# A change to a kernel

A Trainium2 kernel in raw Bass. Each change is traced through the code before it is run; then its result is given, and at the end why.

## The inputs

From the reference program:

~~~python
kernel_name = 'mk_gnn_preln_d2_gnn_r32_7ccac9'
~~~

The reference program's inputs, by name, type and shape:

~~~text
x: float32 [3125, 256]
src: int32 [50000]
dst: int32 [50000]
edge_attr_64: float32 [50000, 64]
edge_type_3: int32 [50000]
L0_gnn_W1: float32 [256, 576]
L0_gnn_b1: float32 [256]
L0_gnn_W2: float32 [256, 256]
L0_gnn_b2: float32 [256]
L0_gnn_W_ih: float32 [768, 256]
L0_gnn_b_ih: float32 [768]
L0_gnn_W_hh: float32 [768, 256]
L0_gnn_b_hh: float32 [768]
L1_gnn_Win: float32 [256, 256]
L1_gnn_b_in: float32 [256]
L1_gnn_Wq: float32 [3, 256, 256]
L1_gnn_bq: float32 [3, 256]
L1_gnn_Wk: float32 [3, 256, 256]
L1_gnn_bk: float32 [3, 256]
L1_gnn_Wv: float32 [3, 256, 256]
L1_gnn_bv: float32 [3, 256]
L1_gnn_Eemb: float32 [3, 3, 256]
L1_gnn_Wo: float32 [3, 256, 256]
L1_gnn_bo: float32 [3, 256]
L1_gnn_ln_g: float32 [3, 256]
L1_gnn_ln_b: float32 [3, 256]
L1_gnn_W1: float32 [256, 256]
L1_gnn_b1: float32 [256]
L1_gnn_W2: float32 [256, 256]
L1_gnn_b2: float32 [256]
~~~

## The kernel

This version passes the check below. Parts that the changes do not touch are left out, as marked.

~~~python
from contextlib import ExitStack
import concourse.bass as bass
from concourse import mybir
F32 = mybir.dt.float32
BF16 = mybir.dt.bfloat16
I32 = mybir.dt.int32
ALU = mybir.AluOpType
ACT = mybir.ActivationFunctionType
AX = mybir.AxisListType
P = 128
NODES, HID, EDGES, ATTR = 3125, 256, 50000, 64
HEADS, DH, LAYERS, TYPES = 4, 64, 3, 3
WIN = 16
WIN0 = 32
BLOCKS = 26
NPAD = BLOCKS * P
NWIN = NPAD // WIN
WPB = P // WIN
NWIN0, WPB0 = NWIN // 2, WPB // 2
RWIN = -(-NODES // WIN)
GT = 4
RING = 4
BODY = GT * RING
NEED = (EDGES + RWIN * (P - 1)) // P
ITERS = -(-NEED // BODY)
TILES = ITERS * BODY
TH = TILES // 2
GROUPS = TILES // GT
ROWS = TILES * P
COLS = 392
# ... lines 31 to 41 stand in the diff
PK = R_DST - R_OH
FAR = 1 << 22
NEGB = -(2.0 ** 100)
B_PREP, B_E0, B_N1 = 1, 2, 3
EPS = 1e-5
LIVE = -(-NODES // P)
PAIRS1 = -(-LIVE // 2)
OLD = 4
HTS = 4
def gnn(nc, a, out):
    ctx = ExitStack()
    with ctx:
# ... lines 54 to 61 left out
        rect = dram("edge_records", (ROWS, REC))
# ... lines 63 to 73 left out
        bigf = sb("big", [P, NWIN0 * SEG])
        big = bigf[:, 0:NWIN0 * HID].rearrange("p (v f) -> p v f", f=HID)
        work = sb("work", [P, NWIN0 * 96 + 5960])
        accr, node = work[:, 0:NWIN0 * 96], work[:, NWIN0 * 96:]
        ring = sb("ring", [P, BODY * 2 * HID])
        side = sb("side", [P, GT * HID])
        ident = sb("ident", [P, P])
        neg = sb("neg", [P, 4 * HEADS * WIN], BF16)
        wtab = sb("wtab", [P, TILES], I32)
        banks = [ctx.enter_context(nc.psum_tensor(f"bank{i}", [P, 512], F32)) for i in range(8)]
        def at(region, off, *shape, parts=P):
            n = 1
            for d in shape:
                n *= d
            v = region[0:parts, off:off + n]
            if len(shape) == 2:
                v = v.rearrange("p (a b) -> p a b", a=shape[0])
            elif len(shape) == 3:
                v = v.rearrange("p (a b c) -> p a b c", a=shape[0], b=shape[1])
            return v
# ... lines 94 to 96 left out
        def events(phase, words):
            return {w: sem(f"{phase}_{w}") for w in words.split()}
        block = ctx.enter_context(nc.Block())
        def need(eng, s, i, base, count, peeled=0):
# ... lines 101 to 103 left out
        def hold(eng):
            eng.sem_inc(entered, 1)
# ... lines 106 to 110 left out
        def pairs(eng, body):
            body(0)
            with eng.Fori(1, BLOCKS // 2) as i:
                body(i)
# ... lines 115 to 130 left out
        class Steps:
            def __init__(self, eng, s, n=0, per=0, base=0):
                self.eng, self.s, self.start, self.per, self.c = eng, s, n * per + base, per, 0
            def go(self, ins):
                ins.then_inc(self.s, 1)
                self.c += 1
            def wait(self):
                self.eng.wait_ge(self.s, self.start + self.c)
            def __call__(self, ins):
                self.go(ins)
                self.wait()
            def end(self):
                assert self.per in (0, self.c), (self.c, self.per)
                return self.c
# ... lines 145 to 148 left out
        win = accr[:, 0:392]
        loc = accr[:, 392:784]
        typ = accr[:, 784:1176]
        pen = accr[:, 1176:1568]
        dsti = accr[:, 1568:1960].bitcast(I32)
        srci = accr[:, 1960:2352].bitcast(I32)
# ... lines 155 to 179 stand in the diff
        stats1 = statistics(ring, 2048)
        stats2 = statistics(ring, 7680)
# ... lines 182 to 188 stand in the diff
        b2c = node[:, 5888:5890]
        wpq = at(node, 0, 2, 512)
        b1row = node[0:1, 1024:1536]
        xb = [node[:, 1536 + 256 * s:1792 + 256 * s] for s in range(2)]
        hb = [node[:, 2048 + 256 * s:2304 + 256 * s] for s in range(2)]
        hT = [at(node, 2560 + 256 * s, 2, P) for s in range(2)]
        hTf = [node[:, 2560 + 256 * s:2816 + 256 * s] for s in range(2)]
        qst = [node[:, 3072 + 256 * s:3328 + 256 * s] for s in range(2)]
        rec = [at(node, 512 * g, GT, REC) for g in range(RING)]
# ... lines 198 to 204 left out
        acc0 = bigf[96:128, :].rearrange("p (v f) -> p v f", f=SEG)
# ... lines 206 to 223 left out
        acc1 = work[:, 0:BLOCKS * 512].rearrange("p (b h n) -> p b h n", h=HEADS, n=P)
# ... lines 225 to 244 left out
        wo = at(ring, 0, HEADS, HID)
# ... lines 246 to 249 left out
        old = [at(ring, 1568 + 512 * s, 2, 2, P) for s in range(OLD)]
# ... lines 251 to 257 left out
        mst = [(at(ring, 7712 + 12 * s, 2, 6), at(ring, 7760 + 16 * s, 8, 2)) for s in range(OLD)]
        mwqf = node[:, E:E + 1024]
        mwq = mwqf.rearrange("p (k h m) -> p k h m", k=2, h=HEADS)
        mkv = [side[:, 512 * s:512 * (s + 1)] for s in range(2)]
        fw1, fw2 = at(node, E, 2, HID), at(node, E + 512, 2, HID)
        fb2 = ring[:, 5664:5920]
# ... lines 264 to 270 stand in the diff
        n0 = events("n0", "h hT_psum hT pq_psum pq")
        n0_x, n0_h, n0_hT, n0_q = (sems(f"n0_{w}", 2) for w in ("x", "hst", "hTst", "qst"))
        e0 = events("e0", "fold_psum fold T_psum T pre_psum pre act seg_psum added mask vstep")
        e0_rec, e0_store = (sems(f"e0_{w}", RING) for w in ("rec", "store"))
        packs = sems("packs", RING)
# ... lines 276 to 287 left out
        HALF = BLOCKS // 2
        UNITS = NWIN * HEADS - (HEADS - 1) * WPB
# ... lines 290 to 296 left out
        def stats_v(step, stats, var, root, n):
# ... lines 298 to 309 left out
            v.tensor_tensor(var_, t0, t1, ALU.add).then_inc(var, 1)
            v.wait_ge(root, n)
# ... lines 312 to 322 left out
        def stats_a(stats, var, root, n):
            nc.scalar.wait_ge(var, n)
            hold(nc.scalar)
            nc.scalar.activation(stats[1][:, 6, :], stats[1][:, 3, :], ACT.Sqrt).then_inc(root, 1)
        @block.sync
        def _(sp):
            def after(s, count):
                sp.wait_ge(s, count)
                hold(sp)
# ... lines 332 to 334 left out
            for v, w in ((srci, "src"), (dsti, "dst"), (typi, "typ")):
                sp.dma_start(v, a[w]).then_inc(pr["idx"], 16)
            sp.dma_start(xall, a["x"].rearrange("(b p) f -> p b f", p=P)).then_inc(pr["x"], 16)
            for v, w in ((wpq, "w_pq"), (b1row, "b1_row"), (w2n, "w2_n"), (b2c, "b2_c")):
                sp.dma_start(v, a[w]).then_inc(pr["weights"], 16)
            for half in range(4):
                sp.dma_start(wgate[:, half, :], a["w_gate"][:, half, :]).then_inc(pr["weights"], 16)
            def load_x_again(i):
# ... lines 343 to 366 stand in the diff
                if not isinstance(it, int):
                    after(e0["T_psum"], it * RING + (g + 1 - RING))
                    for z in range(2):
                        after(gathered[2 * g + z], it * 32)
                    after(e0["vstep"], it * RING + (g + 1 - RING))
# ... lines 372 to 374 left out
            def store_pack(it, g):
                after(e0_rec[g], it * 16 + 16)
                sp.dma_start(packd[bass.ds(it * RING + g, 1), :, :].rearrange("a p (k f) -> (a p) k f", k=GT),
                             rec[g][:, :, R_OH:R_DST]).then_inc(packs[g], 16)
# ... lines 379 to 436 left out
            def put_second(turn_, p):
                ws = slice(2 * p * WPB, (2 * p + len(live(p))) * WPB)
# ... lines 439 to 481 left out
            def output_loads(l):
                after(e1["o_psum"], l * TILES + (TILES - 2 * GT))
                for z in range(2):
                    sp.dma_start(ring[DH * z:DH * (z + 1), 0:1024], lay("w_o", l)).then_inc(layer_loads, 16)
                sp.dma_start(ring[0:DH, 1024:1040], lay("e_T", l)).then_inc(layer_loads, 16)
# ... lines 487 to 516 left out
            for p in range(PAIRS1):
                if p + OLD < PAIRS1:
                    load_old(LAYERS - 1, p + OLD)
                for b in live(p):
                    if b > 1:
                        after(fin["o"], b - 1)
                    sp.dma_start(fbase[b % 2], rows(based, b)).then_inc(f_in[b % 2], 16)
# ... lines 524 to 548 stand in the diff
            for s in range(2):
                steps(pool.memset(recc[s], 0.0))
                steps(pool.memset(recc[s][:, :, R_CNT:R_CNT + 1], 1.0))
            pool.sem_inc(pr["cleared"], 1)
            all_rows = pool.to_reg(ROWS - 1)
            all_nodes = pool.to_reg(NPAD - 1)
            live_nodes = pool.to_reg(LIVE * P - 1)
# ... lines 556 to 576 stand in the diff
            def gather_rows(it):
                for g in range(RING):
                    pool.wait_ge(e0_rec[g], it * 16 + 16)
                    hold(pool)
                    for k in range(GT):
                        t = GT * g + k
                        if not isinstance(it, int) and k % 2 == 0:
                            pool.wait_ge(e0["pre"], it * (BODY // 2) + (t // 2 + 1 - BODY // 2))
                            hold(pool)
                        pool.indirect_dma_start(qg[t], None, qrows, bass.IndirectOffsetOnAxis(
                            ap=rec[g][:, k, R_DST:R_DST + 1].bitcast(I32), axis=0), bounds_check=all_nodes,
                            oob_is_err=False).then_inc(gathered[2 * g + k // 2], 16)
            bodies(pool, gather_rows)
            barrier(pool, B_E0)
            def store_x1(i):
                for s in range(2):
# ... lines 593 to 597 left out
                    pool.dma_start(cntd[:, bass.ds((i * 2 + s) * P, P)], cts[s]).then_inc(n1_out[s], 16)
            pairs(pool, store_x1)
            for s in range(2):
                pool.wait_ge(n1_out[s], 32 * HALF)
            barrier(pool, B_N1)
            def put_hidden(turn_, b):
                pool.wait_ge(mid["hT"], turn_ * LIVE + (b + 1))
# ... lines 605 to 613 left out
            for b in range(LIVE):
                pool.wait_ge(en["base"], b + 1)
                pool.dma_start(rows(based, b), ibase[b % 2]).then_inc(en_base[b % 2], 16)
                put_hidden(0, b)
                ws = slice(b * WPB, (b + 1 if b < LIVE - 1 else BLOCKS) * WPB)
# ... lines 619 to 627 left out
            def edges1(l):
                def gather_kv(it):
                    for g in range(RING):
                        pool.wait_ge(packs[g], (l * ITERS + (ITERS + it)) * 16 + 16)
                        hold(pool)
                        for k in range(GT):
# ... lines 634 to 637 left out
                            pool.indirect_dma_start(kv[t], None, kvrows, bass.IndirectOffsetOnAxis(
                                ap=index[g][:, k:k + 1].bitcast(I32), axis=0), bounds_check=live_nodes,
                                oob_is_err=False).then_inc(gathered[2 * g + k // 2], 16)
# ... lines 641 to 659 left out
        def _(act_):
# ... lines 661 to 663 left out
            def nodes0(i):
                for s in range(2):
                    b = i * 2 + s
                    act_.wait_ge(n0_x[s], i * 16 + 16)
                    need(act_, n0["hT_psum"], i, i * 2, s - 1)
                    need(act_, n0_h[s], i, 0, i * 16)
                    hold(act_)
                    sc_.activation(hb[s], xb[s], ACT.Relu, bias=stats0[1][:, 1, :][:, bass.ds(b, 1)],
                                   scale=stats0[1][:, 0, :][:, bass.ds(b, 1)]).then_inc(n0["h"], 1)
                    act_.wait_ge(n0["h"], i * 2 + (s + 1))
                    act_.dma_start(rows(h0d, b), hb[s]).then_inc(n0_h[s], 16)
                    act_.wait_ge(n0["hT_psum"], i * 2 + (s + 1))
                    need(act_, n0["pq_psum"], i, i * 2, s - 1)
                    need(act_, n0_hT[s], i, 0, i * 16)
                    hold(act_)
                    sc_.activation(hTf[s], banks[s][:, 0:256], ACT.Copy).then_inc(n0["hT"], 1)
                    act_.wait_ge(n0["hT"], i * 2 + (s + 1))
                    act_.dma_start(rows(h0Td, b), hTf[s]).then_inc(n0_hT[s], 16)
                    act_.wait_ge(n0["pq_psum"], i * 2 + (s + 1))
                    need(act_, n0_q[s], i, 0, i * 16)
                    hold(act_)
                    for w in range(WPB0):
                        sc_.activation(big[0:WIN0, bass.ds(b * WPB0 + w, 1), :].rearrange("p a n -> p (a n)"),
                                       banks[2 + s][WIN0 * w:WIN0 * (w + 1), 0:256], ACT.Copy).then_inc(n0["pq"], 1)
                    sc_.activation(qst[s], banks[2 + s][:, 256:512], ACT.Copy).then_inc(n0["pq"], 1)
                    act_.wait_ge(n0["pq"], (i * 2 + (s + 1)) * 5)
                    act_.dma_start(rows(qrows, b), qst[s]).then_inc(n0_q[s], 16)
# ... lines 691 to 701 left out
            def turned0(it, g):
                grp = it * RING + g
                act_.wait_ge(e0["T_psum"], grp + 1)
                if not (isinstance(it, int) and it == 0 and g < 2):
                    act_.wait_ge(e0["pre_psum"], (grp - 1) * 2)
                hold(act_)
                sc_.activation(lh[g % 2], banks[g % 2][0:R_CNT, :], ACT.Copy).then_inc(e0["T"], 1)
                if not (isinstance(it, int) and it == 0):
                    act_.wait_ge(e0_store[g], it * 32)
                hold(act_)
                sc_.activation(mk0[g], banks[g % 2][R_OH:R_CNT, :], ACT.Copy, scale=-1.0, bias=1.0
                               ).then_inc(e0["mask"], 1)
# ... lines 714 to 807 left out
            def root(l, p):
# ... lines 809 to 812 left out
            def norm(l, b):
# ... lines 814 to 820 left out
            def turned(l, b, last=False):
# ... lines 822 to 830 left out
                t.then_inc(mid["hT"], 1)
# ... lines 832 to 868 left out
                following(LAYERS - 1, b)
            hidden_relu(LIVE - 1)
        @block.vector
        def _(v):
# ... lines 873 to 899 stand in the diff
                    b = bass.ds(i * 2 + s, 1)
                    v.bn_stats(stats0[0][:, b, :].rearrange("p a c -> p (a c)"), xall[:, b, :].rearrange("p a f -> p (a f)")
                               ).then_inc(pr["x_read"], 1)
# ... lines 903 to 917 stand in the diff
                v.tensor_scalar(lemat[z], itile[0:NWIN // 2, :], tcol[z], None, ALU.is_ge).then_inc(pr["below"], 1)
            v.wait_ge(pr["win_psum"], 1)
            for z in range(2):
                step(v.tensor_scalar(wtab[:, z * TH:(z + 1) * TH], banks[6 + z][:, 0:TH], float(NWIN - 1), None,
                                     ALU.min))
            step(v.tensor_scalar(wtab0, wtab[0:1, :], 1, None, ALU.arith_shift_right))
# ... lines 924 to 1022 stand in the diff
                for k in range(GT):
                    if not (k == 0 and isinstance(grp, int) and grp == 0):
                        v.wait_ge(e0["added"], grp * GT + k)
                    hold(v)
                    v.tensor_tensor(acc0[:, bass.ds(ws[k], 1), :], acc0[:, bass.ds(ws[k], 1), :],
                                    sum_bank(g)[WIN0 * k:WIN0 * (k + 1), 0:SEG].unsqueeze(1), ALU.add
                                    ).then_inc(e0["added"], 1)
            def pre_add0(it, g, z):
                grp = it * RING + g
                v.wait_ge(e0["pre_psum"], grp * 2 + (z + 1))
# ... lines 1033 to 1038 left out
            def edges0(it):
                for g in range(RING):
                    pre_add0(it, g, 0)
                    early = isinstance(it, int) and it == 0 and g < 2
                    if not early:
                        ws = windows(mybir.EngineType.DVE, it * BODY + (g - 2) * GT, wtab0, NWIN0)
# ... lines 1045 to 1051 left out
                    v.tensor_copy(index0[g].unsqueeze(2).bitcast(I32), rec[g][:, :, R_DST:R_END].bitcast(I32)
                                  ).then_inc(e0["vstep"], 1)
# ... lines 1054 to 1056 left out
            for g in (RING - 2, RING - 1):
                ws = windows(mybir.EngineType.DVE, TILES + (g - RING) * GT, wtab0, NWIN0)
# ... lines 1059 to 1061 left out
            v.tensor_tensor(brz, brz, brzh, ALU.add).then_inc(n1["vstep"], 1)
            v.wait_ge(n1["vstep"], 1)
# ... lines 1064 to 1066 left out
                    st = Steps(v, n1["vstep"], b, 7, 1)
# ... lines 1068 to 1087 left out
            stats_v(Steps(v, n1["vstep"], 0, 0, 1 + 7 * BLOCKS), stats1, pr["var"], pr["root"], 2)
# ... lines 1089 to 1105 left out
            def base(b):
# ... lines 1107 to 1109 left out
                v.tensor_tensor(ibase[b % 2], ix[b % len(ix)], ih[b % 2], ALU.add).then_inc(en["base"], 1)
# ... lines 1111 to 1120 left out
            def edges1(l):
                def softmax_head(it, g):
# ... lines 1123 to 1129 left out
                    ws = None
                    if not (isinstance(it, int) and g < 2):
                        ws = windows(mybir.EngineType.DVE, it * BODY + (g - 2) * GT, wtab[32:33, :], UNITS)
# ... lines 1133 to 1178 left out
                def group(it):
                    for g in range(RING):
                        ws = softmax_head(it, g)
                        softmax_tail(it, g, ws)
                bodies(v, group)
                for g in (RING - 2, RING - 1):
                    t = TILES + (g - RING) * GT
                    ws = windows(mybir.EngineType.DVE, t, wtab[32:33, :], UNITS)
# ... lines 1187 to 1189 left out
            def variance(l, p):
                bst, st4 = mst[p % OLD]
                st, n = Steps(v, mid["vstat"], l, VSTAT, 2 * p + 12 * p), len(live(p))
                mean, var, t0, t1 = (st4[:, j, 0:n] for j in range(2, 6))
# ... lines 1194 to 1209 left out
                v.tensor_tensor(var, t0, t1, ALU.add).then_inc(mid["var"], 1)
                return st
            def scales(l, p, st):
                st4, n = mst[p % OLD][1], len(live(p))
                rstd, nmr, mean, var, t0, t1, root = (st4[:, j, 0:n] for j in range(7))
# ... lines 1215 to 1221 left out
                v.tensor_tensor(nmr, mean, rstd, ALU.mult).then_inc(mid["stat"], 1)
# ... lines 1223 to 1247 left out
            for p in range(PAIRS1):
                for b in live(p):
# ... lines 1250 to 1257 left out
                        v.wait_ge(f_out[b % 2], 16 * (b // 2))
                    sf = Steps(v, e1["vgroup"], b, 1, 3 * LAYERS * GROUPS)
                    sf(v.tensor_tensor(fo[b % 2], banks[7][:, 0:HID], fbase[b % 2], ALU.add))
                    v.tensor_tensor(fo[b % 2], fo[b % 2], fb2, ALU.add).then_inc(fin["o"], 1)
        @block.tensor
# ... lines 1263 to 1272 stand in the diff
            t.then_inc(pr["base_psum"], 1)
            pe.wait_ge(pr["below"], 2)
            for half in range(2):
                for z in range(2):
# ... lines 1277 to 1298 stand in the diff
                    for k in range(2):
                        mm(banks[2 * m + half][:, 0:n], w2n[:, k, P * m:P * (m + 1)],
                           wgate[:, k, 512 * half:512 * half + n], start=k == 0, stop=k == 1)
            for half, n in ((0, 512), (1, 256)):
                for k in range(2):
# ... lines 1304 to 1317 left out
            def pre0(it, g, ws):
                grp = it * RING + g
                pe.wait_ge(e0["T"], grp + 1)
                for z in range(2):
# ... lines 1322 to 1328 left out
                    t.then_inc(e0["pre_psum"], 1)
            def sums0(grp, g):
                pe.wait_ge(e0["act"], grp * 2 + 2)
                pe.wait_ge(e0["vstep"], grp + 1)
# ... lines 1333 to 1342 left out
            def edges0(it, more=True):
                for g in range(RING):
                    ws = windows(mybir.EngineType.PE, it * BODY + g * GT, wtab0, NWIN0)
# ... lines 1346 to 1448 left out
            def edges1(l):
# ... lines 1450 to 1490 left out
                def group(it, more=True):
                    for g in range(RING):
                        ws = windows(mybir.EngineType.PE, it * BODY + g * GT, wtab, NWIN)
# ... lines 1494 to 1507 left out
                messages(TILES - GT, GROUPS - 1, RING - 1)
            def output(l, p):
                q, n = p % OLD, len(live(p))
                pe.wait_ge(m_old[q], l * (32 * len(range(q, PAIRS1, OLD))) + 32 * (p // OLD + 1))
# ... lines 1512 to 1522 stand in the diff
                    t = mm(y, cc[q][:, P * j:P * (j + 1)], eb, start=False, stop=True)
                t.then_inc(mid["y"], 1)
            def opening(l):
                pe.wait_ge(layer_loads, (l + 1) * 96)
                pe.wait_ge(e1["added"], l * TILES + (TILES + 1))
# ... lines 1528 to 1530 left out
                mm(banks[7][0:4, 0:HID], ident[0:1, 0:4], borow, start=False, stop=True).then_inc(mid["eb_psum"], 1)
# ... lines 1532 to 1534 left out
            def turn_block(l, b):
                pe.wait_ge(mid["t"], l * LIVE + (b + 1))
                if b > 1:
                    pe.wait_ge(mid["hT"], (l + 1) * LIVE + (b - 1))
# ... lines 1539 to 1562 left out
            def first_layer(b):
                pe.wait_ge(mid["hT"], LAYERS * LIVE + (b + 1))
# ... lines 1565 to 1642 left out
~~~

## The check

Each version is built for the chip and then run in the instruction-level simulator with its race detector on. The run must end, and the outputs must be finite and agree with the reference within bounds. A version can fail by a data race, a semaphore race, a deadlock, NaN or inf, wrong values, a read of memory that it has not written, or a refusal by the build. The simulator fills memory that was never written with NaN and refuses most reads of bytes that still belong to an earlier tile.

## Change 1, to the kernel above

~~~diff
--- before.py
+++ after.py
@@ -31,11 +31,9 @@
 EPAD = P * COLS
 CH = 7
 CHUNKS = COLS // CH
-QC = 56
-NQ = COLS // QC
-WPP = 26
-PARTS = NWIN // WPP
-PAIRS = QC // (2 * CH)
+STREAMS = 4
+SCOLS = COLS // STREAMS
+TURNS = SCOLS // CH
 REC = 128
 R_OH0, R_ATTR, R_OH, R_CNT, R_DST, R_END = 0, 32, 96, 112, 116, 117
 SEG = HID + 4
@@ -155,25 +153,23 @@
         typi = accr[:, 2352:2744].bitcast(I32)
         pos = accr[:, 2744:3136]
         loc0 = accr[:, 3136:3528]
-        off, cnt, ntl, tbi, zrow = (accr[:, 3528 + NWIN * i:3528 + NWIN * (i + 1)] for i in range(5))
+        off = [accr[:, 3528 + NWIN * i:3528 + NWIN * (i + 1)] for i in range(STREAMS)]
+        ntl = accr[:, 4360:4360 + NWIN]
         toti = accr[:, 4568:4568 + NWIN].bitcast(I32)
-        PE1 = QC + 1
-        hot = at(accr, 4776, WPP, PE1)
-        hotf = accr[:, 4776:4776 + WPP * PE1]
-        run = at(accr, 6258, WPP, PE1)
-        runf = accr[:, 6258:6258 + WPP * PE1]
+        hot = [accr[:, 4776 + 728 * i:4776 + 728 * (i + 1)].bitcast(BF16).rearrange("p (c w) -> p c w", c=CH)
+               for i in range(STREAMS)]
+        chosen = [accr[:, 7688 + 104 * i:7688 + 104 * (i + 1)].bitcast(BF16) for i in range(STREAMS)]
+        upto = [accr[:, 8104 + NWIN * i:8104 + NWIN * (i + 1)] for i in range(STREAMS - 1)]
+        tbi, zrow = accr[:, 8728:8728 + NWIN], accr[:, 8936:8936 + NWIN]
+        winb, iwinb = accr[:, 2352:2548].bitcast(BF16), accr[:, 9144:9248].bitcast(BF16)
         low3 = accr[32:64, 6258:6258 + TILES].bitcast(I32)
         lemat = [accr[0:NWIN // 2, 4776 + TILES * z:4776 + TILES * (z + 1)] for z in range(2)]
-        keep = at(accr, 7740, WPP, PE1)
-        keepf = accr[:, 7740:7740 + WPP * PE1]
-        placed = accr[:, 9222:9278]
         iwin = accr[:, 9278:9278 + NWIN]
         slot = [accr[:, 9784 + 8 * s:9784 + 8 * s + CH].bitcast(I32) for s in range(2)]
         ni, na, nb = (accr[:, 9800 + 8 * i:9800 + 8 * i + CH].bitcast(I32) for i in range(3))
         tcol = [accr[0:NWIN // 2, 9824 + z:9825 + z] for z in range(2)]
         iloc = accr[:, 9832:9832 + WIN0]
         ityp = accr[:, 9864:9867]
-        prod = at(ring, BODY * HID - WPP * QC, WPP, QC)
         recc = [at(side, 0, CH, REC), at(ring, BODY * HID + 4 * 768, CH, REC)]
         xall = big[:, 0:BLOCKS, :]
         stats0 = statistics(node, 4224)
@@ -182,7 +178,8 @@
         itile = ring[:, BODY * REC:BODY * REC + TILES]
         index0 = [node[:, 5200 + GT * g:5200 + GT * (g + 1)] for g in range(RING)]
         wtab0 = node[0:1, 4608:4608 + TILES].bitcast(I32)
-        ones, before = node[:, 4096:4096 + P], node[:, 5216:5216 + P]
+        ones = node[:, 4096:4096 + P]
+        beforeb, afterb, onesb = (node[:, o:o + P // 2].bitcast(BF16) for o in (5216, 5280, 5892))
         blank = at(ring, 0, BODY, REC)
         wgate = at(ring, BODY * HID, 4, 768)
         w2n = at(node, 5376, 2, HID)
@@ -264,7 +261,7 @@
         fuT = [at(ring, 4640 + HID * s, 2, P) for s in range(2)]
         fbase = [side[:, HID * s:HID * (s + 1)] for s in range(2)]
         fo = [side[:, 512 + HID * s:512 + HID * (s + 1)] for s in range(2)]
-        pr = events("pr", "consts idx weights x x_read var root norm cnt pre_psum tile_base base_psum below win_psum "
+        pr = events("pr", "consts idx weights x x_read var root norm hot hot_free rank_psum pos tile_base base_psum below win_psum "
                           "blank cleared rec pool vstep rstep")
         gathered = sems("gathered", 2 * RING)
         pr_attr, pr_scat = sems("pr_attr", 2), sems("pr_scat", 2)
@@ -343,24 +340,25 @@
                 for s in range(2):
                     need_sp(n0["h"], i, i * 2, s - 1)
                     sp.dma_start(xb[s], rows(a["x"], i * 2 + s)).then_inc(n0_x[s], 16)
-            def load_attr(i):
-                for s in range(2):
-                    if isinstance(i, int):
+            def load_attr(m):
+                for s in range(STREAMS):
+                    z = s % 2
+                    if isinstance(m, int) and m == 0 and s < 2:
                         after(pr["cleared"], 1)
                     else:
-                        after(pr_scat[s], i * (16 * CH))
-                    sp.dma_start(recc[s][:, :, R_ATTR:R_ATTR + ATTR], a["attr"].rearrange("(p c) f -> p c f", p=P)[
-                        :, bass.ds(i * (2 * CH) + s * CH, CH), :]).then_inc(pr_attr[s], 16)
+                        after(pr_scat[z], m * (2 * 16 * CH) + s // 2 * (16 * CH))
+                    sp.dma_start(recc[z][:, :, R_ATTR:R_ATTR + ATTR], a["attr"].rearrange("(p c) f -> p c f", p=P)[
+                        :, bass.ds(m * CH + s * SCOLS, CH), :]).then_inc(pr_attr[z], 16)
             load_attr(0)
             after(pr["x_read"], BLOCKS)
             sp.dma_start(big[R_ATTR:R_ATTR + ATTR, :, :], a["w1_attr"].unsqueeze(1).broadcast_to([ATTR, NWIN0, HID])
                          ).then_inc(pr["weights"], 16)
             load_x_again(0)
-            with sp.Fori(1, HALF) as i:
-                load_attr(i)
-                load_x_again(i)
-            with sp.Fori(HALF, CHUNKS // 2) as i:
-                load_attr(i)
+            with sp.Fori(1, HALF) as m:
+                load_attr(m)
+                load_x_again(m)
+            for m in range(HALF, TURNS):
+                load_attr(m)
             after(pr["weights"], 144)
             barrier(sp, B_PREP)
             def load_records(it, g):
@@ -524,25 +522,24 @@
         @block.gpsimd
         def _(pool):
             steps = Steps(pool, pr["pool"])
-            for m in (ident, before, ones):
-                last = pool.memset(m[:, :], 1.0 if m is ones else 0.0)
-                steps(last)
+            for mat in (ident, beforeb, afterb, ones, onesb):
+                steps(pool.memset(mat[:, :], 1.0 if mat is ones or mat is onesb else 0.0))
             steps(pool.affine_select(out=ident[:, :], in_=ident[:, :], compare_op=ALU.not_equal, fill=1.0, base=0,
                                      pattern=[[-1, P]], channel_multiplier=1))
-            steps(pool.affine_select(out=before[:, :], in_=before[:, :], compare_op=ALU.is_ge, fill=1.0, base=0,
+            steps(pool.affine_select(out=beforeb[:, :], in_=beforeb[:, :], compare_op=ALU.is_ge, fill=1.0, base=0,
                                      pattern=[[-1, P]], channel_multiplier=1))
+            steps(pool.affine_select(out=afterb[:, :], in_=afterb[:, :], compare_op=ALU.is_gt, fill=1.0, base=0,
+                                     pattern=[[1, P]], channel_multiplier=-1))
+            for v, n in ((iwin, NWIN), (iloc, WIN0), (ityp, TYPES), (itile, TILES)):
+                steps(pool.iota(v, pattern=[[1, n]], base=0, channel_multiplier=0,
+                                allow_small_or_imprecise_dtypes=True))
+            steps(pool.memset(zrow, 0.0))
+            pool.sem_inc(pr["consts"], 1)
             steps(pool.memset(neg[:, :], 0.0))
             steps(pool.affine_select(out=neg[:, :].rearrange("p (c n) -> p c n", n=WIN),
                                      in_=neg[:, :].rearrange("p (c n) -> p c n", n=WIN),
                                      compare_op=ALU.not_equal, fill=NEGB, base=0, pattern=[[0, 16], [-1, WIN]],
                                      channel_multiplier=1))
-            for v, n in ((iwin, NWIN), (iloc, WIN0), (ityp, TYPES), (itile, TILES)):
-                steps(pool.iota(v, pattern=[[1, n]], base=0, channel_multiplier=0,
-                                allow_small_or_imprecise_dtypes=True))
-            for v, val in ((keepf, 1.0), (zrow, 0.0), (pos, 0.0)):
-                steps(pool.memset(v, val))
-            steps(pool.memset(keep[:, :, 0:1], 0.0))
-            pool.sem_inc(pr["consts"], 1)
             steps(pool.memset(ring[:, 8064:8192], 0.0))
             steps(pool.memset(blank[:, :, :], 0.0))
             steps(pool.memset(blank[:, :, R_DST:R_DST + 1].bitcast(I32), FAR))
@@ -556,21 +553,21 @@
             with pool.Fori(0, ITERS) as i:
                 pool.dma_start(rect[bass.ds(i * (BODY * P), BODY * P), :].rearrange("(p k) f -> p k f", k=BODY),
                                blank).then_inc(pr["blank"], 16)
-            pool.wait_ge(pr["x_read"], BLOCKS)
-            steps(pool.memset(acc0, 0.0))
+            steps(pool.memset(bigf[96:128, BLOCKS * HID:], 0.0))
             pool.wait_ge(pr["blank"], 16 * ITERS)
-            def scatter(i):
-                for s in range(2):
-                    pool.wait_ge(pr["rec"], i * 2 + (s + 1))
-                    pool.wait_ge(pr_attr[s], i * 16 + 16)
+            def scatter(m):
+                for s in range(STREAMS):
+                    z = s % 2
+                    pool.wait_ge(pr["rec"], m * STREAMS + (s + 1))
+                    pool.wait_ge(pr_attr[z], m * 32 + (s // 2 * 16 + 16))
                     hold(pool)
                     for j in range(CH):
-                        pool.indirect_dma_start(rect, bass.IndirectOffsetOnAxis(ap=slot[s][:, j:j + 1], axis=0),
-                                                recc[s][:, j, :], None, bounds_check=all_rows, oob_is_err=False
-                                                ).then_inc(pr_scat[s], 16)
+                        pool.indirect_dma_start(rect, bass.IndirectOffsetOnAxis(ap=slot[z][:, j:j + 1], axis=0),
+                                                recc[z][:, j, :], None, bounds_check=all_rows, oob_is_err=False
+                                                ).then_inc(pr_scat[z], 16)
             scatter(0)
-            with pool.Fori(1, CHUNKS // 2) as i:
-                scatter(i)
+            with pool.Fori(1, TURNS) as m:
+                scatter(m)
             for s in range(2):
                 pool.wait_ge(pr_scat[s], 16 * CH * (CHUNKS // 2))
             barrier(pool, B_PREP)
@@ -873,27 +870,95 @@
             step = Steps(v, pr["vstep"])
             v.wait_ge(pr["idx"], 48)
             v.wait_ge(pr["consts"], 1)
-            hits = [hotf[:, 0:COLS], runf[:, 0:COLS]]
-            scratch = hits[0].bitcast(I32)
+            scratch = accr[:, 4776:4776 + COLS].bitcast(I32)
             step(v.tensor_scalar(scratch, srci, 4, None, ALU.arith_shift_right))
             step(v.tensor_copy(win, scratch))
+            step(v.tensor_copy(typ, typi))
+            step(v.tensor_copy(winb, win))
+            step(v.tensor_copy(iwinb, iwin))
             step(v.tensor_scalar(scratch, srci, WIN - 1, None, ALU.bitwise_and))
             step(v.tensor_copy(loc, scratch))
             step(v.tensor_scalar(scratch, srci, WIN0 - 1, None, ALU.bitwise_and))
             step(v.tensor_copy(loc0, scratch))
-            step(v.tensor_copy(typ, typi))
             step(v.tensor_scalar(pen, win, 0.0, float(FAR), ALU.is_lt, ALU.mult))
-            step(v.tensor_scalar(pen, pen, -1.0, None, ALU.add))
-            v.sem_inc(pr["cnt"], 2)
-            with v.Fori(0, NWIN // 2) as i:
-                for s in range(2):
-                    w = bass.ds(i * 2 + s, 1)
-                    v.wait_ge(pr["cnt"], i * 2 + (s + 1))
-                    v.tensor_scalar(hits[s], win, iwin[:, w], 0.0, ALU.is_equal, ALU.add,
-                                    accum_out=cnt[:, w]).then_inc(pr["cnt"], 1)
-            v.wait_ge(pr["cnt"], NWIN + 2)
-            hold(v)
+            def one_hots(m, s):
+                v.tensor_tensor(hot[s], winb[:, bass.ds(m * CH + s * SCOLS, CH)].unsqueeze(2)
+                                .broadcast_to([P, CH, NWIN]), iwinb.unsqueeze(1).broadcast_to([P, CH, NWIN]),
+                                ALU.is_equal).then_inc(pr["hot"], 1)
+            for s in range(STREAMS):
+                one_hots(0, s)
+            with v.Fori(1, TURNS) as m:
+                for s in range(STREAMS):
+                    v.wait_ge(pr["hot_free"], m * STREAMS + (s + 1 - STREAMS))
+                    hold(v)
+                    one_hots(m, s)
+            v.wait_ge(pr["hot_free"], TURNS * STREAMS)
+            totals = [banks[4 + s][:, 0:NWIN] for s in range(STREAMS)]
+            step(v.tensor_copy(upto[0], totals[0]))
+            step(v.tensor_tensor(upto[1], upto[0], totals[1], ALU.add))
+            step(v.tensor_tensor(upto[2], upto[1], totals[2], ALU.add))
+            step(v.tensor_tensor(ntl, upto[2], totals[3], ALU.add))
+            step(v.tensor_scalar(toti, ntl, float(P - 1), None, ALU.add))
+            step(v.tensor_scalar(toti, toti, 7, None, ALU.arith_shift_right))
+            step(v.tensor_copy(ntl, toti))
+            step(v.tensor_tensor_scan(tbi, ntl, zrow, 0.0, ALU.add, ALU.add))
+            step(v.tensor_tensor(off[0], tbi, ntl, ALU.subtract))
+            step(v.tensor_scalar(off[0], off[0], float(P), None, ALU.mult))
+            for s in range(STREAMS - 1):
+                step(v.tensor_tensor(off[s + 1], off[0], upto[s], ALU.add))
             v.sem_inc(pr["tile_base"], 1)
+            RECS = 10
+            def record(m, s):
+                z = s % 2
+                cols = bass.ds(m * CH + s * SCOLS, CH)
+                if isinstance(m, int) and m == 0 and s < 2:
+                    v.wait_ge(pr["cleared"], 1)
+                else:
+                    v.wait_ge(pr_scat[z], m * (2 * 16 * CH) + s // 2 * (16 * CH))
+                hold(v)
+                st = Steps(v, pr["rstep"], m * STREAMS + s, RECS)
+                def one_hot(first, n, l):
+                    st.go(v.tensor_tensor(recc[z][:, :, first:first + n],
+                                          l[:, cols].unsqueeze(2).broadcast_to([P, CH, n]),
+                                          iloc[:, 0:n].unsqueeze(1).broadcast_to([P, CH, n]), ALU.is_equal))
+                st.go(v.tensor_tensor(ni, pos[:, cols], pen[:, cols], ALU.add))
+                one_hot(R_OH0, WIN0, loc0)
+                st.wait()
+                st.go(v.tensor_scalar(na, ni, P - 1, 2, ALU.bitwise_and, ALU.arith_shift_left))
+                st.go(v.tensor_scalar(nb, ni, 7, GT - 1, ALU.arith_shift_right, ALU.bitwise_and))
+                one_hot(R_OH, WIN, loc)
+                st.wait()
+                st.go(v.tensor_tensor(na, na, nb, ALU.bitwise_or))
+                st.go(v.tensor_tensor(recc[z][:, :, R_CNT + 1:R_DST], typ[:, cols].unsqueeze(2)
+                                      .broadcast_to([P, CH, TYPES]),
+                                      ityp.unsqueeze(1).broadcast_to([P, CH, TYPES]), ALU.is_equal))
+                st.wait()
+                st.go(v.tensor_scalar(nb, ni, 9, 9, ALU.arith_shift_right, ALU.arith_shift_left))
+                st.go(v.tensor_copy(recc[z][:, :, R_DST:R_END].bitcast(I32), dsti[:, cols].unsqueeze(2)))
+                st.wait()
+                st.go(v.tensor_tensor(slot[z], na, nb, ALU.bitwise_or))
+                st.wait()
+                hold(v)
+                v.sem_inc(pr["rec"], 1)
+                assert st.end() == RECS
+            def turn_of_edges(m):
+                for s in range(STREAMS):
+                    v.wait_ge(pr["hot_free"], m * STREAMS + (s + 1 - STREAMS + TURNS * STREAMS))
+                    hold(v)
+                    one_hots(m, s)
+                for i in range(CH):
+                    for s in range(STREAMS):
+                        n = STREAMS * i + s
+                        v.wait_ge(pr["rank_psum"], m * (CH * STREAMS) + (n + 1))
+                        hold(v)
+                        v.scalar_tensor_tensor(chosen[s], hot[s][:, i, :], 1.0, banks[4 + s][:, 0:NWIN], ALU.mult,
+                                               ALU.mult, accum_out=pos[:, bass.ds(m * CH + (s * SCOLS + i), 1)]
+                                               ).then_inc(pr["pos"], 1)
+                v.wait_ge(pr["pos"], m * (CH * STREAMS) + CH * STREAMS)
+                hold(v)
+                for s in range(STREAMS):
+                    record(m, s)
+            turn_of_edges(0)
             v.wait_ge(pr["x"], 16)
             with v.Fori(0, BLOCKS // 2) as i:
                 for s in range(2):
@@ -903,15 +968,10 @@
             v.wait_ge(pr["x_read"], BLOCKS)
             stats_v(step, stats0, pr["var"], pr["root"], 1)
             v.sem_inc(pr["norm"], 1)
-            v.wait_ge(pr["pre_psum"], 1)
-            step(v.tensor_scalar(toti, banks[4][:, 256:256 + NWIN], float(P - 1), None, ALU.add))
-            step(v.tensor_scalar(toti, toti, 7, None, ALU.arith_shift_right))
-            step(v.tensor_copy(ntl, toti))
-            step(v.tensor_tensor_scan(tbi, ntl, zrow, 0.0, ALU.add, ALU.add))
-            v.sem_inc(pr["tile_base"], 1)
-            step(v.tensor_tensor(off, tbi, ntl, ALU.subtract))
-            step(v.tensor_scalar(off, off, float(P), None, ALU.mult))
-            step(v.tensor_tensor(off, off, banks[4][:, 0:NWIN], ALU.add))
+            step(v.memset(bigf[96:128, 0:BLOCKS * HID], 0.0))
+            with v.Fori(1, TURNS) as m:
+                turn_of_edges(m)
+            v.wait_ge(pr["hot_free"], 2 * TURNS * STREAMS)
             v.wait_ge(pr["base_psum"], 1)
             for z in range(2):
                 step(v.tensor_copy(tcol[z], banks[5][0:NWIN // 2, P * z:P * z + 1]))
@@ -924,99 +984,6 @@
             step(v.tensor_scalar(low3, wtab[32:64, :], WPB - 1, None, ALU.bitwise_and))
             step(v.tensor_scalar(wtab[32:64, :], wtab[32:64, :], 256 - WPB, 2, ALU.bitwise_and, ALU.arith_shift_left))
             step(v.tensor_tensor(wtab[32:64, :], wtab[32:64, :], low3, ALU.bitwise_or))
-            RANK = 7
-            class Rank:
-                def __init__(self, q, j, n):
-                    self.st = Steps(v, pr["vstep"], n, RANK, rank_start)
-                    self.cols, self.ws = bass.ds(q * QC, QC), bass.ds(j * WPP, WPP)
-                def offsets(self):
-                    self.st.go(v.tensor_copy(hot[:, :, 0:1], off[:, self.ws].unsqueeze(2)))
-                def compare(self):
-                    self.st.wait()
-                    self.st.go(v.tensor_tensor(
-                        hot[:, :, 1:PE1], win[:, self.cols].unsqueeze(1).broadcast_to([P, WPP, QC]),
-                        iwin[:, self.ws].unsqueeze(2).broadcast_to([P, WPP, QC]), ALU.is_equal))
-                def count(self):
-                    self.st.wait()
-                    self.st.go(v.tensor_tensor_scan(runf, keepf, hotf, 0.0, ALU.mult, ALU.add))
-                def carry(self):
-                    self.st.wait()
-                    hold(v)
-                    self.st.go(v.tensor_copy(off[:, self.ws].unsqueeze(2), run[:, :, QC:PE1]))
-                def select(self):
-                    self.st.go(v.tensor_tensor(prod, run[:, :, 1:PE1], hot[:, :, 1:PE1], ALU.mult))
-                def reduce(self):
-                    self.st.wait()
-                    self.st.go(v.tensor_reduce(placed, prod.rearrange("p w c -> p c w"), AX.X, ALU.add))
-                def place(self):
-                    self.st.wait()
-                    self.st.go(v.tensor_tensor(pos[:, self.cols], pos[:, self.cols], placed, ALU.add))
-                    self.st.wait()
-                def whole(self):
-                    self.offsets(), self.compare(), self.count(), self.carry(), self.select(), self.reduce()
-                    self.place()
-            RECS = 10
-            def record(i, s, r=None):
-                cols = bass.ds(i * (2 * CH) + s * CH, CH)
-                if isinstance(i, int):
-                    v.wait_ge(pr["cleared"], 1)
-                else:
-                    v.wait_ge(pr_scat[s], i * (16 * CH))
-                st = Steps(v, pr["rstep"], i * 2 + s, RECS)
-                def one_hot(first, n, l):
-                    st.go(v.tensor_tensor(recc[s][:, :, first:first + n],
-                                          l[:, cols].unsqueeze(2).broadcast_to([P, CH, n]),
-                                          iloc[:, 0:n].unsqueeze(1).broadcast_to([P, CH, n]), ALU.is_equal))
-                if r:
-                    r.offsets()
-                st.go(v.tensor_tensor(ni, pos[:, cols], pen[:, cols], ALU.add))
-                if r:
-                    r.compare()
-                st.wait()
-                st.go(v.tensor_scalar(na, ni, P - 1, 2, ALU.bitwise_and, ALU.arith_shift_left))
-                st.go(v.tensor_scalar(nb, ni, 7, GT - 1, ALU.arith_shift_right, ALU.bitwise_and))
-                if r:
-                    r.count()
-                st.wait()
-                st.go(v.tensor_tensor(na, na, nb, ALU.bitwise_or))
-                one_hot(R_OH0, WIN0, loc0)
-                if r:
-                    r.carry()
-                    r.select()
-                st.wait()
-                st.go(v.tensor_scalar(nb, ni, 9, 9, ALU.arith_shift_right, ALU.arith_shift_left))
-                one_hot(R_OH, WIN, loc)
-                if r:
-                    r.reduce()
-                st.wait()
-                st.go(v.tensor_tensor(slot[s], na, nb, ALU.bitwise_or))
-                st.go(v.tensor_tensor(recc[s][:, :, R_CNT + 1:R_DST], typ[:, cols].unsqueeze(2)
-                                      .broadcast_to([P, CH, TYPES]),
-                                      ityp.unsqueeze(1).broadcast_to([P, CH, TYPES]), ALU.is_equal))
-                st.go(v.tensor_copy(recc[s][:, :, R_DST:R_END].bitcast(I32), dsti[:, cols].unsqueeze(2)))
-                st.wait()
-                hold(v)
-                v.sem_inc(pr["rec"], 1)
-                if r:
-                    r.place()
-            rank_start = step.c
-            hold(v)
-            with v.Fori(0, PARTS) as j:
-                Rank(0, j, j).whole()
-            assert PARTS == 2 * PAIRS
-            def chunk_pair(q, jj):
-                for s in range(2):
-                    part = jj * 2 + s
-                    record(q * PAIRS + jj, s, Rank(q + 1, part, (q + 1) * PARTS + part))
-            chunk_pair(0, 0)
-            with v.Fori(1, PAIRS) as jj:
-                chunk_pair(0, jj)
-            with v.Fori(1, NQ - 1) as q:
-                with v.Fori(0, PAIRS) as jj:
-                    chunk_pair(q, jj)
-            with v.Fori((NQ - 1) * PAIRS, CHUNKS // 2) as i:
-                for s in range(2):
-                    record(i, s)
             barrier(v, B_PREP)
             def add0(grp, ws, g):
                 v.wait_ge(e0["seg_psum"], grp + 1)
@@ -1263,10 +1230,66 @@
         def _(pe):
             mm = nc.tensor.matmul
             pe.wait_ge(pr["consts"], 1)
+            def counts(m, first=False, last=False):
+                for s in range(STREAMS):
+                    pe.wait_ge(pr["hot"], m * STREAMS + (s + 1))
+                    hold(pe)
+                    for i in range(CH):
+                        t = mm(banks[4 + s][:, 0:NWIN], onesb, hot[s][:, i, :], start=first and i == 0,
+                               stop=last and i == CH - 1)
+                    t.then_inc(pr["hot_free"], 1)
+            counts(0, first=True)
+            with pe.Fori(1, TURNS - 1) as m:
+                counts(m)
+            counts(TURNS - 1, last=True)
             pe.wait_ge(pr["tile_base"], 1)
-            mm(banks[4][:, 0:NWIN], before[:, :], cnt, start=True, stop=True)
-            mm(banks[4][:, 256:256 + NWIN], ones[:, :], cnt, start=True, stop=True).then_inc(pr["pre_psum"], 1)
-            pe.wait_ge(pr["tile_base"], 2)
+            for s in range(STREAMS):
+                mm(banks[4 + s][:, 0:NWIN], ident[:, :], off[s], start=True, stop=True)
+            def ranks(m, pieces=None):
+                def passed(i, s):
+                    pe.wait_ge(pr["pos"], m * (CH * STREAMS) + (STREAMS * i + s + 1))
+                    hold(pe)
+                    return mm(banks[4 + s][:, 0:NWIN], afterb, hot[s][:, i, :], start=False, stop=True,
+                              skip_group_check=True)
+                for i in range(CH):
+                    for s in range(STREAMS):
+                        if i == 0:
+                            pe.wait_ge(pr["hot"], m * STREAMS + (TURNS * STREAMS + s + 1))
+                            hold(pe)
+                        else:
+                            passed(i - 1, s)
+                        mm(banks[4 + s][:, 0:NWIN], beforeb, hot[s][:, i, :], start=False, stop=True,
+                           skip_group_check=True).then_inc(pr["rank_psum"], 1)
+                    if pieces:
+                        pieces(m - 1, i)
+                for s in range(STREAMS):
+                    passed(CH - 1, s).then_inc(pr["hot_free"], 1)
+            ranks(0)
+            pe.wait_ge(pr["weights"], 144)
+            def turned0(i, s):
+                pe.wait_ge(n0["h"], i * 2 + (s + 1))
+                hold(pe)
+                for k in range(2):
+                    t = nc.tensor.transpose(banks[s][:, P * k:P * (k + 1)], hb[s][:, P * k:P * (k + 1)],
+                                            ident[:, :])
+                t.then_inc(n0["hT_psum"], 1)
+            def rows0(i, s):
+                pe.wait_ge(n0["hT"], i * 2 + (s + 1))
+                if not isinstance(i, int):
+                    pe.wait_ge(n0["pq"], (i * 2 + (s - 1)) * 5)
+                hold(pe)
+                mm(banks[2 + s][:, :], hT[s][:, 0, :], wpq[:, 0, :], start=True, stop=False)
+                mm(banks[2 + s][:, :], hT[s][:, 1, :], wpq[:, 1, :], start=False, stop=False)
+                mm(banks[2 + s][:, :], ones[0:1, :], b1row, start=False, stop=True).then_inc(n0["pq_psum"], 1)
+            def node_piece(i, at_):
+                if at_ in (0, 3):
+                    turned0(i, at_ // 3)
+                elif at_ in (2, 5):
+                    rows0(i, at_ // 3)
+            assert TURNS == HALF + 1
+            ranks(1, lambda m, at_: node_piece(0, at_))
+            with pe.Fori(2, TURNS) as m:
+                ranks(m, node_piece)
             for z in range(2):
                 t = nc.tensor.transpose(banks[5][0:NWIN // 2, P * z:P * (z + 1)],
                                         tbi[:, NWIN // 2 * z:NWIN // 2 * (z + 1)], ident[:, :])
@@ -1277,22 +1300,6 @@
                     t = mm(banks[6 + half][:, 0:TH], ones[0:NWIN // 2, :], lemat[z][:, half * TH:(half + 1) * TH],
                            start=z == 0, stop=z == 1)
             t.then_inc(pr["win_psum"], 1)
-            pe.wait_ge(pr["weights"], 144)
-            def nodes0(i):
-                for s in range(2):
-                    b = i * 2 + s
-                    pe.wait_ge(n0["h"], b + 1)
-                    for k in range(2):
-                        t = nc.tensor.transpose(banks[s][:, P * k:P * (k + 1)], hb[s][:, P * k:P * (k + 1)],
-                                                ident[:, :])
-                    t.then_inc(n0["hT_psum"], 1)
-                    pe.wait_ge(n0["hT"], b + 1)
-                    if not isinstance(i, int):
-                        pe.wait_ge(n0["pq"], (i * 2 + (s - 1)) * 5)
-                    mm(banks[2 + s][:, :], hT[s][:, 0, :], wpq[:, 0, :], start=True, stop=False)
-                    mm(banks[2 + s][:, :], hT[s][:, 1, :], wpq[:, 1, :], start=False, stop=False)
-                    mm(banks[2 + s][:, :], ones[0:1, :], b1row, start=False, stop=True).then_inc(n0["pq_psum"], 1)
-            pairs(pe, nodes0)
             barrier(pe, B_PREP)
             for m in range(2):
                 for half, n in ((0, 512), (1, 256)):
@@ -1512,11 +1519,11 @@
                 hold(pe)
                 for j, b in enumerate(live(p)):
                     y = banks[2 + p % 4][:, HID * j:HID * (j + 1)]
+                    for k in range(2):
+                        mm(y[:, P * k:P * (k + 1)], old[q][:, j, k, :], ident[:, :], start=k == 0, stop=False,
+                           is_transpose=True)
                     for h in range(HEADS):
-                        mm(y, acc1[:, b, h, :], wo[:, h, :], start=h == 0,
-                           stop=False)
-                    for k in range(2):
-                        mm(y[:, P * k:P * (k + 1)], old[q][:, j, k, :], ident[:, :], start=False, stop=False)
+                        mm(y, acc1[:, b, h, :], wo[:, h, :], start=False, stop=False)
                     if p == 0 and j == 0:
                         pe.wait_ge(mid["eb"], l + 1)
                         hold(pe)
~~~

### Trace

1. The hunks, in order.
- Constants: `STREAMS=4`, `SCOLS=98`, `TURNS=14`.
- Layout: `off[4]`, `ntl`, bf16 `hot[4]`, `chosen[4]`, `upto[3]`, moved `tbi`/`zrow`, `winb` over `typi`, `iwinb`; `prod` goes.
- Node area: bf16 `beforeb`, `afterb`, `onesb`.
- Semaphores: `cnt` and `pre_psum` become `hot`, `hot_free`, `rank_psum`, `pos`.
- SP: `load_attr` over four streams, two record buffers.
- Pool: masks, earlier `consts`, smaller memset of acc0, no `x_read` wait, scatter by turn.
- Vector: one-hots, totals, offsets, then per turn `pos` and four records; the old scans go.
- PE: counts in banks 4-7, offsets, ranks, node work in pieces on banks 0-3.
- `output`: transposes first, then the `wo` products.

2. Layout. NWIN=208, NWIN0=104, accr is 9984 words wide. `off` takes 3528-4360, `ntl` to 4568, `toti` to 4776. Each `hot` is 728 words = 1456 bf16 = 7*208, ending at 7688. `chosen` ends at 8104, `upto` at 8728, `tbi` at 8936, `zrow` at 9144, `iwinb` at 9248, below `iwin` at 9278. `winb` at 2352-2548 overlaps `typi`; `step(v.tensor_copy(typ, typi))` completes before `winb` is written. `onesb` at 5892-5956 clears `b2c` (5888-5890) and the 5960 end. `beforeb` and `afterb` use 5216-5344, below `w2n` at 5376. Nothing live is overlaid.

3. Are `lemat` and `low3` laid over live `hot`? NEED=585, ITERS=37, TILES=592. `lemat` is 4776-5960 and `low3` 6258-6850. Both are written after `v.wait_ge(pr["hot_free"], 2 * TURNS * STREAMS)`, 112, when PE has read the last one-hot. That closes it.

4. Masks. `beforeb` holds 0 where p-m >= 0 and 1 otherwise, so it is 1 for p<m. `afterb` keeps 0 where m-p > 0, so it is 1 for p>=m. They sum to all ones. Bank 4+s therefore holds offset plus full earlier columns plus earlier partitions: an exclusive rank. The old `pen - 1` is dropped, which matches. Window numbers up to 207 are exact in bf16.

5. Padding edges. A negative window matches nothing, so `pos` is 0 and `pen` is FAR. The slot is 4194304, above ROWS-1=75775, and is skipped through `bounds_check=all_rows`. The removed `pos` memset is harmless: columns m*7+s*98+i cover 0..391 once each.

6. Counting phase. At m=1, s=0 Vector waits `hot_free` >= 1, which PE gives after its seventh matmul on `hot[0]`. At m=13, s=3 it waits 52. PE's waits on `hot` are 1..56. Each bank has one start (turn 0, i=0) and one stop (turn 13). `totals` are read after `hot_free` 56, and PE overwrites the banks only after `tile_base` 1. Offsets are `off[0]+upto[s-1]`, so stream ranges are disjoint.

7. Rank phase, PE against Vector on one bank. Could a collision arise? For (i,s), Vector waits `rank_psum` >= 28m+4i+s+1. PE next touches that bank in `passed(i, s)`, which waits `pos` >= 28m+4i+s+1. At m=0, i=0, s=0: rank 1, read, pos 1, then `afterb`. At m=13, i=6, s=3: rank 392, pos 392, then the last `hot_free`, 112. The accesses alternate strictly. `chosen[s]` is rewritten only after that same chain. `hot[s]` for turn m waits 56+4(m-1)+s+1, behind both PE's last read and Vector's wait for `pos`.

8. Written bits. `mm(banks[4 + s][:, 0:NWIN], ident[:, :], off[s], start=True` sets the bits of all 208 columns on all four quadrants; by the Trainium skill's PSUM page, a matmul without the first flag then adds. Vector reads do not alter bits. Node matmuls start groups only in banks 0-3, so they clear nothing here.

9. Operands of `scalar_tensor_tensor`: one SBUF bf16 tensor, one PSUM fp32 tensor, an immediate, and an fp32 `accum_out`. Only one tensor input is in PSUM, as the skill demands. `chosen` rounds to bf16; if the sum were taken from rounded values, ranks above 256 would be wrong. The VectorE page says the engine computes in fp32, and `pos` is fp32. Whether the sum precedes output rounding is not stated outright, so a small risk remains.

10. Record steps. The `go` calls are ni, one-hot, na, nb, one-hot, or, type, nb, dst, slot: ten, equal to RECS. Every read of `ni`, `na`, `nb` follows a wait; the second write of `nb` follows the wait after the or. Each record ends fully waited.

11. Buffer reuse. Each z gets two chunks of 112 increments per turn, 224. At m=0, s=2 Vector and SP wait `pr_scat[0]` >= 112; at m=13, s=3 they wait 13*224+112=3024; the end is 3136 = 112*28. `pr_attr` rises 32 per turn and the pool waits 16 then 32 on top. Each further attribute DMA is issued only after the scatter that needed the previous one, so two loads never share the count in flight.

12. Deadlock at the start? Vector's turn 0 precedes its x statistics and needs scatters of s=0,1. The pool no longer waits for `x_read` before `scatter(0)`, so it proceeds after the blanks. SP's `load_attr(0)` needs only `cleared` and those scatters. PE finishes `ranks(0)` before waiting weights 144, whose ninth DMA needs `x_read`; Vector reaches that after turn 0. The suspected cycle is not there.

13. Deadlock later? `ranks(m)` carries node pair m-1. Its x load comes from `load_x_again(m-1)`, before SP's `load_attr(m)`. Pieces run turned 0 at i=0, rows 0 at 2, turned 1 at 3, rows 1 at 5, the order in which ScalarE asks. The m values 1..13 serve pairs 0..12, matching HALF=13. Banks 2-3 are reused after `pq` >= (2i+s-1)*5, which is block b-2 complete. Banks 0-1 follow `n0["h"]`, issued after ScalarE has waited on its own earlier `hT`.

14. Clearing acc0. The pool clears columns from 6656 up, outside `xall`. Vector clears 0-6656 of partitions 96-127 after `x_read` 26. The weight DMA takes partitions 32-95 and ScalarE 0-31. Every byte is cleared before the B_PREP barrier.

15. Bank reuse after ranks. The `tbi` transposes in bank 5 follow PE's `pos` waits; `tcol` reads them after `base_psum`. Banks 6-7 are rewritten likewise. `tbi` was complete before `tile_base`.

16. `output`. The k=0 transpose with start clears the bank's bits and sets columns 0-127; k=1 finds clear bits, overwrites and sets 128-255. The skill says an fp32 transpose sets its bits, unlike a 2-byte one; these are fp32. The `wo` products and `eb` then add. For j=1 the clear hits j=0's bits, but that sum is already finished and its data stays. `m_old` is waited before the loop. Operand order matches `in.T @ identity`. Whether a group check objects to a 256-column addition after a 128-column start cannot be settled from the lines; the bits themselves are right.

17. Weighing. No certain fault was met. The riskiest new access is Vector's read of bank 4+s between PE's accumulations, closed by `pe.wait_ge(pr["pos"], m * (CH * STREAMS) + (STREAMS * i + s + 1))`. Remaining doubts are the accumulator rounding and the transpose-led group. The forecast is a pass.

Verdict before the run: it passes the check (chance of passing: 77 in 100).

### Result

The version produced NaN or inf.

~~~text
NonfiniteError: ring has 21296 nan elements, 32.4951171875%
~~~

## Trying a fix

The message reports 21296 NaN elements in an operand on `ring`; 32.495% makes it 65536 elements, or 128 partitions by 512 words. That likely is a pair of `qg` tiles, though their layout is left out. Padding records carry `FAR`, so the bounds-checked gather skips them and their rows keep what `ring` held. In the kernel before the change, `blank` filled words 0 to 2048, `itile` 2048 to 2640 and `prod` 2640 to 4096. The change deleted `prod` and its writes, leaving 1456 words unwritten. If tile 10 is 2560 to 2816, 176 of its words are unwritten, and 121 skipped rows give 21296 exactly. The repair can put finite values there before the gathers. A Pool memset before B_PREP does so once, leaving the new ranking alone. The printed `wgate`, `recc` and 8064 memset cover the upper half.

~~~diff
--- before.py
+++ after.py
@@ -555,4 +555,5 @@
                                blank).then_inc(pr["blank"], 16)
             steps(pool.memset(bigf[96:128, BLOCKS * HID:], 0.0))
+            steps(pool.memset(ring[:, BODY * REC + TILES:BODY * HID], 0.0))
             pool.wait_ge(pr["blank"], 16 * ITERS)
             def scatter(m):
~~~

The memset covers words 2640 to 4096 and is waited on before Pool's B_PREP barrier, so rows skipped in the first trip now leave zeros in those words. It overlaps neither `blank`, `itile`, `wgate` nor `recc[1]`, and `prod` held these words during preparation, so a race there is unlikely. No tensor grows, and the extra step comes after the earlier Pool steps. The remaining risk is a later fault hidden so far, chiefly the transpose-led group in `output`. Chance of passing: 80 in 100.

The patched version passed the check.

The pass confirms that some of the words 2640-4096 of `ring` needed a writer; it does not show which gathered rows the message counted. The patch cures the fault and gives up nothing of the change beyond one more waited Pool memset; beside the 8064 memset would also do. It was not run on a chip. "121 skipped rows give 21296 exactly" is one split of several, since 105 rows in tile 10 and 11 in tile 11 give it too. The layout of `qg` was guessed, as "likely" says.

## Why change 1 failed

A row that a bounds-checked gather skips writes nothing, so `qg[t]` keeps its old bytes. `bounds_check=all_nodes` with `oob_is_err=False` and the message bear this out; that memory never written is filled with NaN comes from the check. Before the change the finite products in `prod` protected these rows by accident. A chip would read leftovers: the blank record's zero one-hots may mask finite ones but not non-finite ones. The consumers are left out.

The trace in hindsight. Step 1 noted "`prod` goes" and step 2 ended "Nothing live is overlaid". Step 2 checked only new overlays in `accr` and the node area. It never asked which later read relied on the bytes that the removed `select` wrote in `ring`.

Step 5 applied the skipped out-of-range index to the scatter only. No step visited `gather_rows`, where the same `FAR` does its work.

The printed code showed the hole, though not the layout of `qg`: `steps(pool.memset(ring[:, 8064:8192], 0.0))` already fills the tail of `ring`, a sign that its first contents matter. Step 17 therefore ranked the wrong accesses as riskiest, and its forecast of a pass was wrong. Its doubts about accumulator rounding and the transpose-led group did not fail the patched version, which keeps both.

To carry over. When a change deletes a scratch buffer, list the bytes that only it wrote and look for later reads of them that no other write is sure to precede. A gather that skips out-of-range indices is one such case, because its skipped rows expose whatever the region held before.
